# A change to a kernel

A Trainium2 kernel in raw Bass. Each change is traced through the code before it is run; then its result is given, and at the end why.

## The inputs

The reference program's inputs, by name, type and shape:

~~~text
x: float32 [16, 64, 512]
ctx_4096: float32 [16, 64, 512]
L0_attn_Wqkv: float32 [1536, 512]
L0_attn_q_ln_w: float32 [512]
L0_attn_q_ln_b: float32 [512]
L0_attn_k_ln_w: float32 [512]
L0_attn_k_ln_b: float32 [512]
L0_attn_Wout: float32 [512, 512]
L0_xattn_Wq: float32 [4096, 512]
L0_xattn_Wk: float32 [1024, 512]
L0_xattn_Wv: float32 [1024, 512]
L0_xattn_Wd: float32 [512, 4096]
L0_ffn_W_gate: float32 [512, 8]
L0_ffn_b_gate: float32 [8]
L0_ffn_W_e: float32 [8, 512, 512]
L0_ffn_b_e: float32 [8, 512]
~~~

## The kernel

This version passes the check below. Parts that the changes do not touch are left out, as marked.

~~~python
from contextlib import ExitStack
import concourse.bass as bass
from concourse import mybir
F32 = mybir.dt.float32
F32R = mybir.dt.float32r
I32 = mybir.dt.int32
ALU = mybir.AluOpType
ACT = mybir.ActivationFunctionType
AX = mybir.AxisListType
P = 128
B, S, D = 16, 64, 512
TOK = B * S
NT = TOK // P
C = D // P
NH, HD = 32, 16
HPC = P // HD
G, HG, DK = 8, 4, 128
HALF = TOK // 2
TH = NT // 2
E = 8
CLIP = 8.0
EPS = 1e-5
# ... lines 23 to 29 stand in the diff
    def link(self, ins):
        self.k += 1
        ins.then_inc(self.sem, 1)
        self.eng.wait_ge(self.sem, self.base + self.k)
def wait(eng, sem, value):
    if not isinstance(value, int) or value > 0:
        eng.wait_ge(sem, value)
def products(nc, out, lhs, rhs, start=True, stop=True):
    (lh, ll), (rh, rl) = lhs, rhs
# ... lines 39 to 47 stand in the diff
        chain.link(nc.vector.scalar_tensor_tensor(y, t, 1.5, y, ALU.add, ALU.mult))
def self_attention(nc, top, nt, x_rows, x_cols, w_qkv, w_out, ln_cols, alibi_bias, head_rows, ctx_cols, w_q):
    with ExitStack() as ctx:
        def sb(name, shape, dt=F32):
            return ctx.enter_context(nc.sbuf_tensor(name, shape, dt))
        def split(name, shape):
            return sb(name + "_hi", shape, F32R), sb(name + "_lo", shape, F32R)
        def sem(name):
            return ctx.enter_context(nc.semaphore(name))
        x_tok, ident = top["x_tok"], top["ident"]
        raw, wqkv = top["raw"], top["big"]
        wout = split("wout", [P, C, D])
        xt_raw = sb("xt_raw", [P, C, P])
        xt = split("xt", [P, C, P])
        qk_tok = sb("qk_tok", [P, 2, D])
        qk_col = sb("qk_col", [P, 2, C, P])
        k_col = sb("k_col", [P, 2, C, P])
        v_tok = sb("v_tok", [P, 2, D])
        qz = split("qz", [P, C, 2, P])
        kblk = [a[:].rearrange("p c (b h t) -> p c b h t", b=2, h=HPC) for a in top["xt"]]
        v_pair = sb("v_pair", [P, NH // 2, 2, 2, 2, HD], F32R)
        probs = sb("probs", [P, NH, S])
        pt = split("pt", [P, 2, HPC // 2, P])
        att = sb("att", [P, D])
        ot = split("ot", [P, C, P])
        bias = sb("alibi", [P, NH, S])
        heads = sb("heads", [P, HPC])
        lnp = sb("lnp", [P, 4, C])
        st6 = sb("st6", [P, 2, 6])
# ... lines 77 to 82 stand in the diff
            return ctx.enter_context(nc.psum_tensor(name, [P, D], F32))
        R = [ps("aR0"), ps("aR1")]
        SC = [ps("aS0"), ps("aS1")]
        T = [ps("aT0"), ps("aT1")]
        O, Y = ps("aO"), ps("aY")
        OY = [O, Y]
        raw_in = [sem(f"raw_in{i}") for i in range(SLOTS)]
        w_hi = sem("w_hi")
        w_lo = [sem("w_lo_dve"), sem("w_lo_pool")]
        x_in, par_in = sem("x_in"), sem("par_in")
        xt_in, xt_hi, xt_lo = sem("xt_in"), sem("xt_hi"), sem("xt_lo")
        zeroed, ident_z, ident_in = sem("zeroed"), sem("ident_z"), sem("ident_in")
        qkv_done = sem("qkv_done")
        clipped = sem("clipped")
        v_swapped = sem("v_swapped")
        qk_normed = sem("qk_normed")
        qt_done, kt_done = sem("qt_done"), sem("kt_done")
        q_affine, k_affine = sem("q_affine"), sem("k_affine")
        qz_hi, qz_lo = sem("qz_hi"), sem("qz_lo")
        k_hi, k_split = sem("a_k_hi"), sem("k_split")
        kblk_hi, kblk_lo = sem("kblk_hi"), sem("kblk_lo")
        v_hi, v_lo = sem("a_v_hi"), sem("a_v_lo")
        scores_done = sem("scores_done")
        masked = sem("masked")
        row_max = sem("row_max")
        shifted = sem("shifted")
        exp_done = sem("exp_done")
        summed, inverse = sem("summed"), sem("inverse")
        pt_done = sem("pt_done")
        pt_hi, pt_lo = sem("pt_hi"), sem("pt_lo")
        pv_done = sem("pv_done")
        att_out = sem("att_out")
        att_scaled, att_done = sem("att_scaled"), sem("att_done")
# ... lines 116 to 122 stand in the diff
            return v_pair[h * S:(h + 1) * S, :, part, b, h, :]
        block = ctx.enter_context(nc.Block())
        NU = 3 * C + C
        LATER = 2 * C + HG
        BANKS = R + SC
        EARLY = range(NT - 2)
        LATER_AT = {NT - 2: range(0, 4), NT - 1: range(4, 9), NT: range(9, LATER)}
        def weight(n):
            return (wqkv, n) if n < 3 * C else (wout, n - 3 * C)
        @block.sync
        def _(sp):
            sp.dma_start(xt_raw[:], x_cols[0]).then_inc(xt_in, 16)
            for n in range(NU):
                if n >= SLOTS:
# ... lines 137 to 143 stand in the diff
            sp.dma_start(x_tok[:].rearrange("p (t d) -> p t d", t=NT), x_rows).then_inc(x_in, 16)
            def swap_v(n):
                sp.wait_ge(clipped, 3 * n + 3)
                for h in range(2):
                    sp.dma_start(v_tok[h * S:(h + 1) * S, 1, :],
                                 v_tok[(1 - h) * S:(2 - h) * S, 0, :]).then_inc(v_swapped, 16)
            def load_x(n):
                sp.wait_ge(xt_hi, n)
                sp.wait_ge(xt_lo, n)
                sp.dma_start(xt_raw[:], x_cols[n]).then_inc(xt_in, 16)
            def load_later(m):
                src = ctx_cols[m // 2, m % 2] if m < 2 * C else w_q[0, m - 2 * C]
                sp.dma_start(raw[:, m % SLOTS, :], src).then_inc(raw_in[m % SLOTS], 16)
            load_x(1)
            swap_v(0)
            for m in range(SLOTS):
                sp.wait_ge(w_lo[m % 2], (NU - SLOTS + m) // 2 + 1)
                load_later(m)
            with sp.Fori(2, NT) as n:
                load_x(n)
                swap_v(n - 1)
            swap_v(NT - 1)
            for m in range(SLOTS, LATER):
                sp.wait_ge(later_lo, m - SLOTS + 1)
                load_later(m)
        @block.tensor
        def _(pe):
            def project(n, js):
                pe.wait_ge(xt_hi, n + 1)
                pe.wait_ge(xt_lo, n + 1)
                for j in js:
                    wait(pe, clipped, 3 * n + max(j - 1, 0))
                    if isinstance(n, int):
                        for m in range(2):
                            pe.wait_ge(w_lo[m], C * (j + 1) // 2)
# ... lines 179 to 195 left out
            def scores(i, cs):
                if 0 in cs:
                    pe.wait_ge(qz_hi, i + 1)
                    pe.wait_ge(qz_lo, i + 1)
                    pe.wait_ge(kblk_hi, i + 1)
                for c in cs:
                    pe.wait_ge(kblk_lo, 4 * i + c + 1)
                    wait(pe, masked, 4 * i + max(c - 1, 0))
                    for b in range(2):
                        last = products(nc, SC[c % 2][:, :], [a[:, c, b, :] for a in qz],
                                        [a[:, c, b, :, :] for a in kblk], start=(b == 0), stop=(b == 1))
                    last.then_inc(scores_done, 1)
# ... lines 208 to 223 left out
                    pe.wait_ge(v_hi, i + 1)
                    pe.wait_ge(v_lo, 2 * i + 2)
                if c == 1:
                    wait(pe, y_added, i)
                wait(pe, att_out, 4 * i + c - 1)
                for j in range(HPC // 2):
                    cols = OY[c % 2][:, j * P:(j + 1) * P]
                    v = v_pair[:, HPC // 2 * c + j, :, :, :, :]
                    nc.tensor.matmul(cols, pt[1][:, c % 2, j, :], v, start=True, stop=False)
                    last = nc.tensor.matmul(cols, pt[0][:, c % 2, j, :], v, start=False, stop=True)
                last.then_inc(pv_done, 1)
            def turn_att(i):
                pe.wait_ge(att_scaled, i + 1)
                pe.wait_ge(pt_lo, 4 * i + 4)
                for c in range(C):
                    last = nc.tensor.transpose(T[0][:, c * P:(c + 1) * P], att[:, c * P:(c + 1) * P], ident[:])
                last.then_inc(att_done, 1)
            def project_out(i):
                pe.wait_ge(ot_hi, i + 1)
                pe.wait_ge(ot_lo, i + 1)
                pe.wait_ge(att_out, 4 * i + 4)
                for c in range(C):
                    last = products(nc, Y[:, :], [a[:, c, :] for a in ot], [a[:, c, :] for a in wout],
# ... lines 247 to 255 stand in the diff
                if one:
                    turn_q(i + 1)
                if before:
                    project_out(i - 1)
                if two:
                    project(i + 2, (0,))
                turn_probs(i, 0, one)
                turn_probs(i, 1, one)
                if two:
                    project(i + 2, (1,))
                weigh(i, 0)
                turn_probs(i, 2, one)
                weigh(i, 1)
                turn_probs(i, 3, one)
                if two:
                    project(i + 2, (2,))
                weigh(i, 2)
                weigh(i, 3)
            pe.wait_ge(ident_in, 1)
            project(0, range(3))
            turn_k(0)
            turn_q(0)
            project(1, range(3))
            for m in range(2):
                pe.wait_ge(w_lo[m], NU // 2)
# ... lines 281 to 283 left out
            step(NT - 2, two=False)
            step(NT - 1, one=False, two=False)
# ... lines 286 to 291 left out
        def _(act):
# ... lines 293 to 342 left out
            def later(ms):
                for m in ms:
                    act.wait_ge(raw_in[m % SLOTS], 16 * ((NU + m) // SLOTS) + 16)
                    if m == 0:
                        act.wait_ge(qkv_done, 3 * NT)
                    nc.scalar.activation(wqkv[0][:, m, :], raw[:, m % SLOTS, :], ACT.Copy).then_inc(later_hi, 1)
            def step(i, before=True, one=True, two=True):
# ... lines 350 to 352 left out
                if two:
# ... lines 354 to 360 left out
                if not two:
# ... lines 362 to 368 left out
                        spread_k(i + 1, (2 * c, 2 * c + 1))
                if one:
                    spread_v(i + 1)
            split_x(0)
            for n in range(NU):
                act.wait_ge(raw_in[n % SLOTS], 16 * (n // SLOTS) + 16)
                w, at = weight(n)
                nc.scalar.activation(w[0][:, at, :], raw[:, n % SLOTS, :], ACT.Copy).then_inc(w_hi, 1)
            act.wait_ge(par_in, 48)
            act.wait_ge(zeroed, 3)
            split_x(1)
            affine(0, 1)
            split_k(0)
            affine(0, 0)
            spread_q(0)
            spread_k(0, range(HPC))
            spread_v(0)
            step(0, before=False)
            with act.Fori(1, NT - 2) as i:
                step(i)
            step(NT - 2, two=False)
            step(NT - 1, one=False, two=False)
            later(LATER_AT[NT])
            att_hi(NT - 1)
# ... lines 393 to 399 stand in the diff
            def clip_v(n):
                wait(dve, v_hi, n)
                wait(dve, v_lo, 2 * n)
                clip(n, 2, v_tok[:, 0, :])
# ... lines 404 to 413 stand in the diff
                chain.link(last)
                nc.vector.memset(tmp2[:], 0.0)
# ... lines 416 to 423 stand in the diff
                last.then_inc(qk_normed, 1)
            def k_lo(n):
                dve.wait_ge(k_hi, n + 1)
                wait(dve, kblk_lo, 4 * n)
                nc.vector.tensor_tensor(k_col[:, 1, :, :].bitcast(F32R), qk_col[:, 1, :, :], k_col[:, 0, :, :],
                                        ALU.subtract).then_inc(k_split, 1)
            def half(f):
                return slice(f * NH // 2, (f + 1) * NH // 2)
            def mask(i, cs):
                if 0 in cs:
                    wait(dve, pt_done, 4 * i)
                for c in cs:
                    dve.wait_ge(scores_done, 4 * i + c + 1)
                    hs = slice(HPC * c, HPC * (c + 1))
                    nc.vector.scalar_tensor_tensor(probs[:, hs, :], SC[c % 2][:, :].rearrange("p (h k) -> p h k", k=S),
                                                   HD ** -0.5, bias[:, hs, :], ALU.mult, ALU.add).then_inc(masked, 1)
                    if c % 2 == 1:
                        f = c // 2
                        dve.wait_ge(masked, 4 * i + c + 1)
                        nc.vector.tensor_reduce(mx[:, half(f)], probs[:, half(f), :], AX.X, ALU.max).then_inc(row_max, 1)
            def sums(i, f):
                if f == 0:
                    wait(dve, att_scaled, i)
                dve.wait_ge(exp_done, 2 * i + f + 1)
                nc.vector.tensor_reduce(den[:, half(f)], probs[:, half(f), :], AX.X, ALU.add).then_inc(summed, 1)
            def invert(i):
                dve.wait_ge(summed, 2 * i + 2)
                nc.vector.reciprocal(den[:], den[:]).then_inc(inverse, 1)
            def probs_lo(i, c):
                dve.wait_ge(pt_hi, 4 * i + c + 1)
                nc.vector.tensor_tensor(pt[1][:, c % 2, :, :].rearrange("p j t -> p (j t)"), T[1 - c % 2][:, :],
                                        pt[0][:, c % 2, :, :].rearrange("p j t -> p (j t)").bitcast(F32),
                                        ALU.subtract).then_inc(pt_lo, 1)
            def gather(i, c):
# ... lines 458 to 460 left out
                for b in range(2):
                    rows = slice(b * S, (b + 1) * S)
                    parts = OY[c % 2][rows, :].rearrange("p (j x b gd) -> p j b gd x", x=2, b=2, gd=2 * HD)[:, :, b, :, :]
                    last = nc.vector.tensor_reduce(att[rows, c * P:(c + 1) * P].rearrange("p (j gd) -> p j gd", gd=2 * HD),
                                                   parts, AX.X, ALU.add)
                last.then_inc(att_out, 1)
            def att_lo(i):
                dve.wait_ge(ot_hi, i + 1)
                nc.vector.tensor_tensor(ot[1][:].rearrange("p c t -> p (c t)"), T[0][:, :],
                                        ot[0][:].rearrange("p c t -> p (c t)").bitcast(F32),
                                        ALU.subtract).then_inc(ot_lo, 1)
            def add_out(i):
                dve.wait_ge(y_done, i + 1)
                rows = x_tok[:, bass.ds(i * D, D)]
                nc.vector.tensor_tensor(rows, Y[:, :], rows, ALU.add).then_inc(y_added, 1)
            def step(i, before=True, one=True, two=True):
                mask(i, (0, 1))
                if before:
                    att_lo(i - 1)
                mask(i, (2, 3))
                if one:
                    clip_v(i + 1)
                    k_lo(i + 1)
                else:
                    nt.stats(dve, EARLY)
                sums(i, 0)
                if before:
                    add_out(i - 1)
                if two:
                    clip_q(i + 2)
                probs_lo(i, 0)
                probs_lo(i, 1)
# ... lines 493 to 523 stand in the diff
            step(0, before=False)
            with dve.Fori(1, NT - 2) as i:
                step(i)
            step(NT - 2, two=False)
            step(NT - 1, one=False, two=False)
            nt.norm(EARLY)
            att_lo(NT - 1)
            nt.split_lo(dve, EARLY, BANKS)
            add_out(NT - 1)
        @block.gpsimd
        def _(pool):
            def split_x(n):
                pool.wait_ge(xt_hi, n + 1)
                nc.gpsimd.tensor_tensor(xt[1][:], xt_raw[:], xt[0][:].bitcast(F32), ALU.subtract).then_inc(xt_lo, 1)
            def spread_k(n):
                pool.wait_ge(k_split, n + 1)
                wait(pool, scores_done, 4 * n)
                for c in range(C):
                    k = k_col[:, 1, c, :].rearrange("p (b t) -> p b t", b=2).unsqueeze(2)
                    nc.gpsimd.tensor_tensor(kblk[1][:, c, :, :, :], k.broadcast_to([P, 2, HPC, S]),
                                            heads[:].unsqueeze(1).unsqueeze(3).broadcast_to([P, 2, HPC, S]),
                                            ALU.mult).then_inc(kblk_lo, 1)
            def spread_q(n):
                pool.wait_ge(qz_hi, n + 1)
                for b in range(2):
                    cols = slice(b * S, (b + 1) * S)
# ... lines 550 to 555 stand in the diff
                    pool.wait_ge(kblk_lo, 4)
                else:
                    pool.wait_ge(att_scaled, n)
                for h in range(2):
                    for b in range(2):
                        last = nc.gpsimd.tensor_tensor(v_place(1, b, h), v_heads(b, h),
                                                       v_place(0, b, h).bitcast(F32), ALU.subtract)
                    last.then_inc(v_lo, 1)
                    pool.wait_ge(v_lo, 2 * n + h + 1)
            def shift(i, f):
                hf = slice(f * NH // 2, (f + 1) * NH // 2)
                v = probs[:, hf, :]
                pool.wait_ge(row_max, 2 * i + f + 1)
                nc.gpsimd.tensor_tensor(v, v, mx[:, hf].unsqueeze(2).broadcast_to([P, NH // 2, S]),
                                        ALU.subtract).then_inc(shifted, 1)
            def scale(i):
                pool.wait_ge(inverse, i + 1)
                pool.wait_ge(att_out, 4 * i + 4)
                v = att[:].rearrange("p (h d) -> p h d", d=HD)
                nc.gpsimd.tensor_tensor(v, v, den[:].unsqueeze(2).broadcast_to([P, NH, HD]),
                                        ALU.mult).then_inc(att_scaled, 1)
            def later(ms):
                for m in ms:
                    pool.wait_ge(later_hi, m + 1)
                    nc.gpsimd.tensor_tensor(wqkv[1][:, m, :], raw[:, m % SLOTS, :], wqkv[0][:, m, :].bitcast(F32),
                                            ALU.subtract).then_inc(later_lo, 1)
            def step(i, one=True, two=True):
                spread_v(i)
                shift(i, 0)
                if two:
                    split_x(i + 2)
                shift(i, 1)
# ... lines 588 to 596 stand in the diff
                                    pattern=[[-1, P]], channel_multiplier=1).then_inc(ident_in, 1)
            split_x(0)
            for n in range(1, NU, 2):
                pool.wait_ge(w_hi, n + 1)
                w, at = weight(n)
                nc.gpsimd.tensor_tensor(w[1][:, at, :], raw[:, n % SLOTS, :], w[0][:, at, :].bitcast(F32),
                                        ALU.subtract).then_inc(w_lo[1], 1)
                if n < 7:
                    a = (qz[0], qz[1], v_pair)[n // 2]
                    nc.gpsimd.memset(a[:].bitcast(F32), 0.0).then_inc(zeroed, 1)
            split_x(1)
            pool.wait_ge(zeroed, 3)
            pool.wait_ge(par_in, 48)
            spread_q(0)
            spread_k(0)
            step(0)
            with pool.Fori(1, NT - 2) as i:
                step(i)
            step(NT - 2, two=False)
            step(NT - 1, one=False, two=False)
            later(LATER_AT[NT])
class NormTurn:
    def __init__(self, nc, ctx, name, top):
        self.nc, self.x_tok, self.ident, self.xt = nc, top["x_tok"], top["ident"], top["xt"]
        def sb(part, shape):
            return ctx.enter_context(nc.sbuf_tensor(name + part, shape, F32))
        self.st6, self.mv = sb("_st6", [P, NT, 6]), sb("_mv", [P, NT, 2])
        self.rstd, self.tmp = sb("_rstd", [P, NT]), sb("_tmp", [P, NT])
        self.step, self.normed, self.turned, self.hi, self.lo = [
            ctx.enter_context(nc.semaphore(name + part)) for part in ("_step", "_normed", "_turned", "_hi", "_lo")]
# ... lines 627 to 629 left out
    def stats(self, dve, ts):
        nc, chain = self.nc, Chain(dve, self.step, self.steps)
        for t in ts:
            last = nc.vector.bn_stats(self.st6[:, t, :], self.row(t))
        chain.link(last)
        for t in ts:
            last = nc.vector.bn_aggr(self.mv[:, t, :], self.st6[:, t, :])
        chain.link(last)
        self.steps += chain.k
    def invert(self, dve, ts):
        chain, cols = Chain(dve, self.step, self.steps), slice(ts[0], ts[-1] + 1)
        rsqrt(self.nc, chain, self.mv[:, cols, 1], self.rstd[:, cols], self.tmp[:, cols])
        self.steps += chain.k
    def norm(self, ts):
        for t in ts:
            self.nc.vector.tensor_scalar(self.row(t), self.row(t), self.mv[:, t, 0:1], self.rstd[:, t:t + 1],
                                         ALU.subtract, ALU.mult).then_inc(self.normed, 1)
# ... lines 647 to 660 left out
    def split_lo(self, dve, ts, banks):
        for t in ts:
            dve.wait_ge(self.hi, t + 1)
            self.nc.vector.tensor_tensor(self.xt[1][:, :, t * P:(t + 1) * P],
                                         banks[t % len(banks)][:, :].rearrange("p (c t) -> p c t", c=C),
                                         self.xt[0][:, :, t * P:(t + 1) * P].bitcast(F32),
                                         ALU.subtract).then_inc(self.lo, 1)
def cross_attention(nc, top, nt, nt2, w_q, w_kv, w_d, causal_bias, w_e):
    with ExitStack() as ctx:
        def sb(name, shape, dt=F32):
            return ctx.enter_context(nc.sbuf_tensor(name, shape, dt))
        def split(name, shape):
            return sb(name + "_hi", shape, F32R), sb(name + "_lo", shape, F32R)
        def sem(name):
            return ctx.enter_context(nc.semaphore(name))
        x_tok, ident = top["x_tok"], top["ident"]
        raw, xt = top["raw"], top["xt"]
# ... lines 678 to 692 left out
        def ps(name):
            return ctx.enter_context(nc.psum_tensor(name, [P, D], F32))
# ... lines 695 to 701 left out
        w_hi, w_lo = sem("c_w_hi"), sem("c_w_lo")
# ... lines 703 to 723 left out
        def _(sp):
            for n in range(FIRST):
                sp.dma_start(raw[:, n, :], w_kv[0, n]).then_inc(raw_in[n], 16)
            sp.dma_start(mask[:], causal_bias).then_inc(mask_in, 16)
            def stream(g):
                for j in range(PER):
                    if j >= HG and isinstance(g, int) and g == G - 1:
                        return
                    wait(sp, w_lo, unit(g, j) - RING + 1)
                    src = w_d[g, j] if j < HG else w_q[g + 1, j - HG] if j < 2 * HG else w_kv[g + 1, j - 2 * HG]
                    sp.dma_start(raw[:, slot(j)[0], :], src).then_inc(raw_in[slot(j)[0]], 16)
# ... lines 735 to 738 left out
            sp.wait_ge(w_lo, unit(G - 1, HG))
            for e in range(2):
                sp.dma_start(raw[:, e * C:(e + 1) * C, :],
                             w_e[e].rearrange("c p h -> p c h")).then_inc(top["we_in"][e], 16)
        @block.tensor
        def _(pe):
            def project_q(p, g, hf):
                for h in range(HG):
                    wait(pe, w_lo, PER * (g - 1) + FIRST + HG + h + 1)
# ... lines 748 to 759 left out
            def project_k(p, g, hf):
                pe.wait_ge(w_lo, PER * g + 1)
# ... lines 762 to 767 left out
            def project_v(p, g, hf):
                pe.wait_ge(w_lo, PER * g + 2)
# ... lines 770 to 780 left out
            def scores(s, ts):
                pe.wait_ge(q_lo, 4 * s + 4)
                pe.wait_ge(k_lo, s + 1)
                for t in ts:
                    wait(pe, st_out, 4 * s + t - 1)
                    last = products(nc, SC[t % 2][:, :], [a[:, t * P:(t + 1) * P] for a in k],
                                    [a[:, 2 * t:2 * t + 2, :, :] for a in q])
                    last.then_inc(keyed, 1)
# ... lines 789 to 817 left out
            def project_out(s, g, more):
                pe.wait_ge(w_lo, PER * g + FIRST + HG)
# ... lines 820 to 831 left out
            def step(s, g, hf, more=True):
# ... lines 833 to 842 left out
                if more:
                    scores(s + 1, (0, 1))
                    turn_v(s + 1)
                    scores(s + 1, (2, 3))
# ... lines 847 to 854 left out
            scores(0, (0, 1))
            turn_v(0)
            scores(0, (2, 3))
# ... lines 858 to 866 left out
        def _(act):
            def weights_hi(g, js):
                for j in js:
                    if g is None:
                        act.wait_ge(raw_in[j % RING], 16 * (j // RING) + 16)
                        src = raw[:, j % RING, :]
                        dst = wkv[0][:, j, :, :].rearrange("p c d -> p (c d)")
                    else:
                        n, use = slot(j)
                        act.wait_ge(raw_in[n], 16 * (2 * g + use) + 16)
                        src = raw[:, n, :]
# ... lines 878 to 886 left out
                    nc.scalar.activation(dst, src, ACT.Copy).then_inc(w_hi, 1)
# ... lines 888 to 927 left out
            def experts_hi(e):
# ... lines 929 to 931 left out
                for n in range(e * C, (e + 1) * C):
                    nc.scalar.activation(we[0][:, n, :], raw[:, n, :], ACT.Copy).then_inc(top["we_hi"], 1)
# ... lines 934 to 973 left out
        def _(dve):
            def lo(dst, src, hi, done):
                return nc.vector.tensor_tensor(dst, src, hi.bitcast(F32), ALU.subtract).then_inc(done, 1)
# ... lines 977 to 997 left out
            def mask_scores(s):
                wait(dve, pt_done, 2 * s)
                for u in range(2):
                    dve.wait_ge(scores_done, 2 * s + u + 1)
                    rows = probs[:, 2 * u:2 * u + 2, :, :, :].rearrange("p t r b k -> p (t r b) k")
                    nc.vector.scalar_tensor_tensor(rows, T[u][:, :].rearrange("p (n k) -> p n k", k=S), DK ** -0.5,
                                                   mask[:].unsqueeze(1).broadcast_to([P, 2 * HG, S]),
                                                   ALU.mult, ALU.add).then_inc(masked, 1)
# ... lines 1006 to 1009 left out
            def invert(s):
                dve.wait_ge(exp_done, s + 1)
                nc.vector.tensor_reduce(den[:], probs[:].rearrange("p t r b k -> p (t r b) k"), AX.X,
                                        ALU.add).then_inc(summed, 1)
                dve.wait_ge(summed, s + 1)
                nc.vector.reciprocal(den[:], den[:]).then_inc(inverse, 1)
            def add_out(s, hf, ts):
                for t in ts:
                    dve.wait_ge(y_done, 4 * s + t + 1)
                    row = nt.row(hf * TH + t)
                    nc.vector.tensor_tensor(row, R[t % 2][:, :], row, ALU.add).then_inc(y_added, 1)
            def step(s, hf, first=False, more=True):
# ... lines 1022 to 1029 left out
                invert(s)
# ... lines 1031 to 1034 left out
                else:
                    dve.wait_ge(y_added, 4 * s)
                    nt2.stats(dve, EARLY)
# ... lines 1038 to 1040 left out
                else:
                    nt2.invert(dve, EARLY)
# ... lines 1043 to 1050 left out
            nt.stats(dve, LATE)
            nt.invert(dve, LATE)
# ... lines 1053 to 1065 left out
            for t in range(TH - 1):
                add_out(2 * G - 1, 1, [t])
                dve.wait_ge(y_added, 4 * (2 * G - 1) + t + 1)
                nt2.stats(dve, [TH + t])
            add_out(2 * G - 1, 1, [TH - 1])
        @block.gpsimd
        def _(pool):
            def weights_lo(g, js):
                for j in js:
                    pool.wait_ge(w_hi, unit(g, j) + 1)
                    if g is None:
                        n, w, at = j % RING, wkv, j
                    else:
                        n = slot(j)[0]
                        w, at = (wd, j) if j < HG else (wq, j - HG) if j < 2 * HG else (wkv, j - 2 * HG)
                    if w is wd:
                        dst, hi = w[1][:, at, :], w[0][:, at, :]
                    else:
                        dst, hi = [w[m][:, at, :, :].rearrange("p c d -> p (c d)") for m in (1, 0)]
                    nc.gpsimd.tensor_tensor(dst, raw[:, n, :], hi.bitcast(F32), ALU.subtract).then_inc(w_lo, 1)
            def softmax(s):
                v2 = probs[:].rearrange("p t r b k -> p (t r b) k")
                pool.wait_ge(row_max, s + 1)
                nc.gpsimd.tensor_tensor(v2, v2, mx[:].unsqueeze(2).broadcast_to([P, 4 * TH, S]),
                                        ALU.subtract).then_inc(shifted, 1)
                pool.wait_ge(inverse, s + 1)
                nc.gpsimd.tensor_tensor(v2, v2, den[:].unsqueeze(2).broadcast_to([P, 4 * TH, S]),
                                        ALU.mult).then_inc(probs_done, 1)
            def step(s, g, hf):
                softmax(s)
                last = isinstance(g, int) and g == G - 1
                if hf == 0:
                    weights_lo(g, range(HG if last else 2 * HG))
                elif not last:
                    weights_lo(g, range(2 * HG, PER))
            weights_lo(None, range(FIRST))
# ... lines 1102 to 1108 left out
            for n in range(2 * C):
                pool.wait_ge(top["we_hi"], n + 1)
                nc.gpsimd.tensor_tensor(we[1][:, n, :], raw[:, n, :], we[0][:, n, :].bitcast(F32),
                                        ALU.subtract).then_inc(top["we_lo"], 1)
def experts(nc, top, nt, nt_out, w_gate, b_gate, w_e, b_e, before, out):
    with ExitStack() as ctx:
        def sb(name, shape, dt=F32):
            return ctx.enter_context(nc.sbuf_tensor(name, shape, dt))
        def split(name, shape):
            return sb(name + "_hi", shape, F32R), sb(name + "_lo", shape, F32R)
        def sem(name):
            return ctx.enter_context(nc.semaphore(name))
        x_tok = top["x_tok"]
        xt = top["xt"]
        raw = top["raw"][:].rearrange("p (e c) d -> p e c d", e=2)
# ... lines 1124 to 1138 left out
        def ps(name):
            return ctx.enter_context(nc.psum_tensor(name, [P, D], F32))
# ... lines 1141 to 1154 left out
        def _(sp):
            def load(e, par):
                wait(sp, we_lo, C * (e - 1))
                sp.dma_start(raw[:, par, :, :], w_e[e].rearrange("c p h -> p c h")).then_inc(we_in[par], 16)
# ... lines 1159 to 1206 left out
        def _(act):
            def weights_hi(n, par):
                act.wait_ge(we_in[par], 16 * n + 16)
                wait(act, item_done, NT * (2 * n + par - 1))
                for c in range(C):
                    nc.scalar.activation(we[0][:, par, c, :], raw[:, par, c, :], ACT.Copy).then_inc(we_hi, 1)
# ... lines 1213 to 1239 left out
        def _(dve):
            chain = Chain(dve, step_d, 0)
            def bias(e, t):
                dve.wait_ge(item_done, NT * e + t + 1)
                wait(dve, relu_done, NT * e + t - 3)
                nc.vector.tensor_tensor(pre[:, t % 4, :], F[t % 4][:, :], be[:, bass.ds(e * D, D)],
                                        ALU.add).then_inc(biased, 1)
            def add(e, t):
                dve.wait_ge(relu_done, NT * e + t + 1)
                row = nt.row(t)
                nc.vector.tensor_tensor(row, act_out[:, t % 4, :], row, ALU.add).then_inc(added, 1)
# ... lines 1251 to 1253 left out
            def choose():
                dve.wait_ge(gate_done, 1)
                chain.link(nc.vector.tensor_tensor(logits[:], GT[:, 0:NT * E].rearrange("p (t e) -> p t e", e=E),
                                                   bg[:].unsqueeze(1).broadcast_to([P, NT, E]), ALU.add))
# ... lines 1258 to 1260 left out
                chain.link(nc.vector.tensor_tensor(ties[:], other, mine, ALU.is_equal))
                chain.link(nc.vector.tensor_tensor(ties[:], ties[:], pred[:].unsqueeze(1).broadcast_to([P, NT, E, E]),
                                                   ALU.mult))
                chain.link(nc.vector.tensor_tensor(beats[:], beats[:], ties[:], ALU.add))
                chain.link(nc.vector.tensor_reduce(rank[:], beats[:], AX.X, ALU.add))
                nc.vector.tensor_scalar(share[:].rearrange("p (e t) -> p t e", t=NT), rank[:], 1.5, 0.5,
                                        ALU.is_lt, ALU.mult).then_inc(chosen, 1)
                dve.wait_ge(chosen, 1)
            def expert(e, par, last=False):
                pick(e, par)
                for t in range(NT):
                    bias(e, t)
                    if t >= 2:
                        add(e, t - 2)
                    else:
                        add(e - 1, t + NT - 2)
                    if last and t >= 2:
                        dve.wait_ge(added, NT * e + t - 1)
                        nt_out.stats(dve, [t - 2])
                    if last and t == TH + 1:
                        nt_out.invert(dve, range(TH))
                    if last and t == TH + 2:
                        nt_out.norm(range(TH))
            nt.stats(dve, [NT - 1])
            nt.invert(dve, LATE)
# ... lines 1286 to 1288 left out
            nc.vector.tensor_tensor(wg[1][:], wg_raw[:], wg[0][:].bitcast(F32), ALU.subtract).then_inc(wg_lo, 1)
# ... lines 1290 to 1297 left out
            for t in range(4, NT):
                bias(0, t)
                for done in ((0,), (1, 2), (3, 4), (5,))[t - 4]:
                    add(0, done)
# ... lines 1302 to 1308 left out
            add(E - 1, NT - 2)
            dve.wait_ge(added, NT * E - 1)
            nt_out.stats(dve, [NT - 2])
            add(E - 1, NT - 1)
            dve.wait_ge(added, NT * E)
            nt_out.stats(dve, [NT - 1])
            nt_out.invert(dve, range(TH, NT))
            nt_out.norm(range(TH, NT))
        @block.gpsimd
        def _(pool):
            def weights_lo(e, par):
                for c in range(C):
                    pool.wait_ge(we_hi, C * e + c + 1)
                    nc.gpsimd.tensor_tensor(we[1][:, par, c, :], raw[:, par, c, :], we[0][:, par, c, :].bitcast(F32),
                                            ALU.subtract).then_inc(we_lo, 1)
            with pool.Fori(1, E // 2) as n:
                weights_lo(2 * n, 0)
                weights_lo(2 * n + 1, 1)
def program(nc, io, out):
    with ExitStack() as ctx:
        def split(name, shape):
            return [ctx.enter_context(nc.sbuf_tensor(f"{name}_{part}", shape, F32R)) for part in ("hi", "lo")]
        top = {
            "x_tok": ctx.enter_context(nc.sbuf_tensor("x_tok", [P, NT * D], F32)),
            "ident": ctx.enter_context(nc.sbuf_tensor("ident", [P, P], F32)),
            "raw": ctx.enter_context(nc.sbuf_tensor("raw", [P, SLOTS, D], F32)),
            "xt": split("x_cols", [P, C, TOK]),
            "big": split("big", [P, 3 * C, D]),
            "we_in": [ctx.enter_context(nc.semaphore(f"we_in{e}")) for e in range(2)],
            "we_hi": ctx.enter_context(nc.semaphore("we_hi")),
            "we_lo": ctx.enter_context(nc.semaphore("we_lo")),
# ... lines 1340 to 1387 left out
~~~

## The check

Each version is built for the chip and then run in the instruction-level simulator with its race detector on. The run must end, and the outputs must be finite and agree with the reference within bounds. A version can fail by a data race, a semaphore race, a deadlock, NaN or inf, wrong values, a read of memory that it has not written, or a refusal by the build. The simulator fills memory that was never written with NaN and refuses most reads of bytes that still belong to an earlier tile.

## Change 1, to the kernel above

~~~diff
--- before.py
+++ after.py
@@ -23,7 +23,6 @@
 SLOTS = 8
 RING = 5
 RSQRT_MAGIC = 1597463007.0
-RSQRT_OPS = 2 + 3 * 3
 class Chain:
     def __init__(self, eng, sem, base):
         self.eng, self.sem, self.base, self.k = eng, sem, base, 0
@@ -39,9 +38,11 @@
     nc.tensor.matmul(out, ll, rh, start=start, stop=False)
     nc.tensor.matmul(out, lh, rl, start=False, stop=False)
     return nc.tensor.matmul(out, lh, rh, start=False, stop=stop)
+def rsqrt_start(nc, chain, var, y):
+    chain.link(nc.vector.tensor_scalar(var, var, EPS, None, ALU.add))
+    return nc.vector.tensor_scalar(y.bitcast(I32), var.bitcast(I32), -0.5, RSQRT_MAGIC, ALU.mult, ALU.add)
 def rsqrt(nc, chain, var, y, t):
-    chain.link(nc.vector.tensor_scalar(var, var, EPS, None, ALU.add))
-    chain.link(nc.vector.tensor_scalar(y.bitcast(I32), var.bitcast(I32), -0.5, RSQRT_MAGIC, ALU.mult, ALU.add))
+    chain.link(rsqrt_start(nc, chain, var, y))
     for _ in range(3):
         chain.link(nc.vector.tensor_tensor(t, y, y, ALU.mult))
         chain.link(nc.vector.scalar_tensor_tensor(t, t, -0.5, var, ALU.mult, ALU.mult))
@@ -77,6 +78,7 @@
         mv = sb("mv", [P, 2, 2])
         rstd = sb("rstd", [P, 2])
         tmp2 = sb("tmp2", [P, 2])
+        halves = sb("halves", [P, 2, 2])
         mx = sb("mx", [P, NH])
         den = sb("den", [P, NH])
         def ps(name):
@@ -116,7 +118,8 @@
         ot_hi, ot_lo = sem("ot_hi"), sem("ot_lo")
         y_done, y_added = sem("y_done"), sem("y_added")
         later_hi, later_lo = sem("later_hi"), sem("later_lo")
-        step_n = sem("a_step_n")
+        step_0, step_n = sem("a_step_0"), sem("a_step_n")
+        guessed, newton, inverted = sem("guessed"), sem("newton"), sem("inverted")
         def v_heads(b, h):
             return v_tok[h * S:(h + 1) * S, int(h != b), :].rearrange("p (r g d) -> p r g d", g=2, d=HD)[:, :, h, :]
         def v_place(part, b, h):
@@ -137,7 +140,7 @@
                     sp.wait_ge(w_lo[n % 2], (n - SLOTS) // 2 + 1)
                 src = w_qkv[n] if n < 3 * C else w_out[n - 3 * C]
                 sp.dma_start(raw[:, n % SLOTS, :], src).then_inc(raw_in[n % SLOTS], 16)
-                if n == SLOTS - 1:
+                if n == 3 * C - 1:
                     sp.dma_start(lnp[:], ln_cols).then_inc(par_in, 16)
                     sp.dma_start(heads[:], head_rows).then_inc(par_in, 16)
                     sp.dma_start(bias[:], alibi_bias).then_inc(par_in, 16)
@@ -247,9 +250,9 @@
                                     start=(c == 0), stop=(c == C - 1))
                 last.then_inc(y_done, 1)
             def step(i, before=True, one=True, two=True):
+                scores(i, (0, 1))
                 if one:
                     turn_k(i + 1)
-                scores(i, (0, 1))
                 if before:
                     turn_att(i - 1)
                 scores(i, (2, 3))
@@ -393,7 +396,7 @@
             nt.split_hi(act, EARLY, BANKS)
         @block.vector
         def _(dve):
-            STEPS_N = 2 + RSQRT_OPS
+            STEPS_N = 3
             def clip(n, item, dst):
                 dve.wait_ge(qkv_done, 3 * n + item + 1)
                 nc.vector.tensor_scalar(dst, R[item % 2][:, :], CLIP, -CLIP, ALU.min, ALU.max).then_inc(clipped, 1)
@@ -404,10 +407,9 @@
             def clip_q(n):
                 wait(dve, qt_done, n)
                 clip(n, 0, qk_tok[:, 0, :])
-            def stats(n):
+            def stats(n, chain):
                 wait(dve, kt_done, n)
                 clip(n, 1, qk_tok[:, 1, :])
-                chain = Chain(dve, step_n, STEPS_N * n)
                 dve.wait_ge(clipped, 3 * n + 2)
                 for j in range(2):
                     last = nc.vector.bn_stats(st6[:, j, :], qk_tok[:, j, :])
@@ -416,8 +418,8 @@
                 for j in range(2):
                     last = nc.vector.bn_aggr(mv[:, j, :], st6[:, j, :])
                 chain.link(last)
-                return chain
             def norm(n):
+                wait(dve, inverted, n - 1)
                 for j in range(2):
                     last = nc.vector.tensor_scalar(qk_tok[:, j, :], qk_tok[:, j, :], mv[:, j, 0:1], rstd[:, j:j + 1],
                                                    ALU.subtract, ALU.mult)
@@ -493,31 +495,38 @@
                 sums(i, 1)
                 invert(i)
                 if two:
-                    chain = stats(i + 2)
+                    chain = Chain(dve, step_n, STEPS_N * i)
+                    stats(i + 2, chain)
+                    rsqrt_start(nc, chain, mv[:, :, 1], rstd[:]).then_inc(guessed, 1)
                 gather(i, 0)
                 probs_lo(i, 2)
                 gather(i, 1)
                 probs_lo(i, 3)
                 if two:
-                    rsqrt(nc, chain, mv[:, :, 1], rstd[:], tmp2[:])
                     norm(i + 2)
                 elif not one:
                     nt.invert(dve, EARLY)
                 gather(i, 2)
                 gather(i, 3)
-            for n in range(0, NU, 2):
-                dve.wait_ge(w_hi, n + 1)
-                w, at = weight(n)
-                nc.vector.tensor_tensor(w[1][:, at, :], raw[:, n % SLOTS, :], w[0][:, at, :].bitcast(F32),
-                                        ALU.subtract).then_inc(w_lo[0], 1)
+            def weights_lo(ns):
+                for n in ns:
+                    dve.wait_ge(w_hi, n + 1)
+                    w, at = weight(n)
+                    nc.vector.tensor_tensor(w[1][:, at, :], raw[:, n % SLOTS, :], w[0][:, at, :].bitcast(F32),
+                                            ALU.subtract).then_inc(w_lo[0], 1)
+            weights_lo(range(0, 3 * C, 2))
+            chain0 = Chain(dve, step_0, 0)
             clip_q(0)
-            rsqrt(nc, stats(0), mv[:, :, 1], rstd[:], tmp2[:])
+            stats(0, chain0)
+            rsqrt(nc, chain0, mv[:, :, 1], rstd[:], tmp2[:])
             norm(0)
             clip_v(0)
+            weights_lo(range(3 * C, NU, 2))
             dve.wait_ge(zeroed, 3)
             k_lo(0)
             clip_q(1)
-            rsqrt(nc, stats(1), mv[:, :, 1], rstd[:], tmp2[:])
+            stats(1, chain0)
+            rsqrt(nc, chain0, mv[:, :, 1], rstd[:], tmp2[:])
             norm(1)
             dve.wait_ge(par_in, 48)
             dve.wait_ge(x_in, 16)
@@ -550,6 +559,19 @@
                     last = nc.gpsimd.tensor_tensor(qz[1][:, :, b, cols], qk_col[:, 0, :, cols],
                                                    qz[0][:, :, b, cols].bitcast(F32), ALU.subtract)
                 last.then_inc(qz_lo, 1)
+            def invert(n):
+                pool.wait_ge(guessed, n - 1)
+                var, y, t = mv[:, :, 1], rstd[:], tmp2[:]
+                chain = Chain(pool, newton, 12 * (n - 2))
+                chain.link(nc.gpsimd.tensor_tensor(var, var, halves[:, 0, :], ALU.mult))
+                for k in range(3):
+                    chain.link(nc.gpsimd.tensor_tensor(t, y, y, ALU.mult))
+                    chain.link(nc.gpsimd.tensor_tensor(t, t, var, ALU.mult))
+                    chain.link(nc.gpsimd.tensor_tensor(t, t, halves[:, 1, :], ALU.add))
+                    last = nc.gpsimd.tensor_tensor(y, t, y, ALU.mult)
+                    if k < 2:
+                        chain.link(last)
+                last.then_inc(inverted, 1)
             def spread_v(n):
                 pool.wait_ge(v_hi, n + 1)
                 if isinstance(n, int) and n == 0:
@@ -588,9 +610,13 @@
                 if one:
                     spread_k(i + 1)
                     spread_q(i + 1)
-                if not two:
+                if two:
+                    invert(i + 2)
+                else:
                     later(LATER_AT[i])
                 scale(i)
+            nc.gpsimd.memset(halves[:, 0, :], -0.5)
+            nc.gpsimd.memset(halves[:, 1, :], 1.5)
             nc.gpsimd.memset(ident[:], 0.0).then_inc(ident_z, 1)
             pool.wait_ge(ident_z, 1)
             nc.gpsimd.affine_select(out=ident[:], in_=ident[:], compare_op=ALU.not_equal, fill=1.0, base=0,
~~~

### Trace

1. Hunks in order.
- `RSQRT_OPS` is deleted. `rsqrt_start` is split from `rsqrt` (eps add, then bit guess).
- `halves` [P,2,2] and the semaphores `a_step_0`, `guessed`, `newton`, `inverted` are added.
- The parameter DMAs move from n == 7 to n == 11.
- In the PE `step`, `scores(i, (0, 1))` now precedes `turn_k(i + 1)`.
- DVE: `STEPS_N` = 3, `stats` takes a chain, and `norm` waits `inverted`. The loop's Newton steps leave DVE. The low weight parts split into n = 0..10 and n = 12, 14.
- Pool: `invert(n)` on `mv`, `rstd`, `tmp2`, plus two memsets of `halves`.

2. `RSQRT_OPS`: its only printed use was the old `STEPS_N`, now replaced. `NormTurn` counts with `chain.k`. Left-out lines cannot be checked for other uses.

3. Does the refactored `rsqrt` keep its chain count? `rsqrt_start` links the eps add, returns the guess, and the outer `chain.link` links that: 2 + 9 = 11, as before. The inner link is emitted first, so the guess reads `var` after its wait. In the prologue `chain0` runs on `step_0`: stats 2 + rsqrt 11 = 13 for n = 0, then 14..26 for n = 1, because the same object keeps `k`. Counts match.

4. Count on `step_n`. Step i links `bn_stats`, `bn_aggr` and the eps add: 3. The guess increments only `guessed`. Bases are 0 at i = 0, 3 at i = 1, 15 at i = 5. Each wait names exactly the increment just issued by the only incrementing engine, so no other increment can meet it.

5. Count on `newton`. One link for the half scaling, then 4 + 4 + 3 links: 12, with the thirteenth instruction incrementing `inverted`. Base `12 * (n - 2)`: n = 2 gives 0, n = 3 gives 12, n = 7 gives 60. `guessed` waits are `n - 1`: 1 for n = 2, 6 for n = 7; DVE supplies one per step i = 0..5. `norm(n)` waits `inverted >= n - 1`: skipped for n = 0 and 1, then 1..6. Steps 6 and 7 have `two=False` and make none of these. Balanced.

6. Values: var + eps is multiplied by -0.5 once. Then t = y·y, t·(-0.5 var), +1.5, times y, three times. This matches the removed fused form up to rounding. The guess read the unscaled var on DVE, and Pool scales only after `guessed`.

7. Do DVE and Pool collide on `mv`, `rstd` or `tmp2`? In step i DVE memsets `tmp2`, writes `mv`, then `rstd`, then increments `guessed`. The memset has no increment, but it sits ahead of the linked `bn_aggr`, and the Trainium skill's page on PSUM calls the VectorE queue strict FIFO; its vector page warns that FIFO alone does not make a read-after-write safe, and here a semaphore on a later instruction is also waited for. Pool's writes follow `guessed`. DVE returns to these bytes in `norm`, after `inverted`. The last Pool instruction waits for the preceding links, so `inverted` covers every access. The next `bn_aggr` follows that `norm`. `norm` reads `mv[:, j, 0:1]`, which Pool never writes.

8. Is `halves` ready? The two memsets carry no increment. They precede `memset(ident).then_inc(ident_z, 1)` and `pool.wait_ge(ident_z, 1)` on the same engine. The hazard stated for GpSimd concerns partitions another core wrote; here each core reads its own partitions. The first read comes in step 0, after many further semaphore waits. All 4 columns are written before it.

9. Legality: Pool operands are all fp32 SBUF [P,2] views; `mv[:, :, 1]` has step 2 and matches `halves[:, 0, :]` in shape. None is PSUM. `halves` takes 16 bytes, and four semaphores bring this block to about 60.

10. Parameter DMAs: still three increments, 48, on `par_in`; n = 11 lies inside the 16-trip loop. The readers wait 48 later. SP reaches n = 11 after `w_lo[1] >= 2`, which Pool supplies without parameters. No blockage.

11. Does splitting the low weight parts deadlock the prologue? DVE's first part brings `w_lo[0]` to 6. PE `project(0, j)` needs 2, 4, 6 of each. SP at n = 12 and 14 needs `w_lo[0]` 3 and 4. Pool runs its odd units to 8 on `w_hi` alone, and the ACT high parts need only raw data. Then `clip_q(0)`, `stats(0)` and `clip_v(0)` need `qkv_done` 1, 2, 3, with `project(0, 2)` waiting on `clipped` 1. All arrive. Units 12 and 14 follow, giving `w_lo[0]` = 8, which PE wants only after `project(1)`. `project(1)` waits for `clipped` 3 and 4. The 4 is `clip_q(1)`, behind `k_lo(0)`, which needs ACT's `split_k(0)`; that needs `turn_k(0)`, issued before `project(1)`. SP's `load_x(1)` does not wait for the last low parts. Closed.

12. Are raw slots 4 and 6 reused too early? `load_later(4)` waits `w_lo[0] >= (8 + 4)//2 + 1` = 7, and `load_later(6)` waits 8: the moved units themselves.

13. PE reorder. Does `scores(i, (0, 1))` need something `turn_k` waited for? Its own waits are `qz_hi`, `qz_lo`, `kblk_hi` at i + 1, `kblk_lo` 4i + c + 1, and `masked` 4i. At i = 1, `masked` 4 frees both SC banks. Pool made `kblk_lo` and `qz_lo` in step i - 1, before `invert`. `turn_k` still stands ahead of `turn_att`; its body is left out, but delaying it cannot release its own bank sooner. DVE's `mask(i, (0, 1))` needs `pt_done` 4i, from the previous PE step, so `turn_k` is not needed first.

14. Loop deadlock with `inverted`? DVE in step i stops at `norm(i + 2)`, after `probs_lo(i, 3)`. Pool must pass `spread_k(i + 1)`, `spread_q(i + 1)` and `guessed`. `k_split` i + 2 was issued earlier by DVE, which has also passed `scores_done` 4i + 4 in `mask(i, (2, 3))`. `qz_hi` i + 2 comes from ACT after `turn_q(i + 1)`, whose input is the previous step's `norm(i + 1)`. ACT's exact order is left out. However, DVE has passed `probs_lo(i, 3)`, so all `pt_hi` of step i exist, and even PE's `weigh(i, 3)` needs `att_out` 4i + 2, given by `gather(i, 1)` before `norm`. No printed predecessor needs `gather(i, 2)` or `scale(i)`.

15. The other direction: `guessed` for step i needs `clip` of K for i + 2, hence `project(i + 2, (1,))`, hence `xt_lo` i + 3 from Pool's `split_x(i + 2)`, which precedes `invert`. `scale(i)` then waits for `att_out` 4i + 4, supplied by DVE after `norm`. The next PE `turn_att(i)` waits for `att_scaled` i + 1 only in step i + 1. No cycle appears.

16. Weighing: no printed fault is found. The riskiest access is Pool's in-place Newton work on `rstd` and `mv` shared with DVE, closed by `pool.wait_ge(guessed, n - 1)` and `wait(dve, inverted, n - 1)`. The remaining risk lies in the ACT order and the left-out `turn_k`. The forecast is a pass.

Verdict before the run: it passes the check (chance of passing: 86 in 100).

### Result

The version passed the check.

## Why change 1 passed

A near version deadlocked:

~~~text
DeadlockException: Deadlock detected!
simulate(): machine quiescent with 14 timeline(s) still parked — deadlock:
  The program has branches, so an instruction said to be still to come may never run.
  Core 0: PE is stuck at I-245 (EventSemaphore, just before kernel.py:39): w_lo_dve (Sem128) is 6 and must be >= 8. Everything found on this core that adds to it has run; DVE I-1302 (TensorTensor, kernel.py:512) is the last in program order.
  Core 0: SP is stuck at I-96 (DMACopy, kernel.py:156): w_lo_dve (Sem128) is 6 and must be >= 7. Everything found on this core that adds to it 
~~~

From that version to this one (the hunks that bear on the fault; 11 others are left out):

~~~diff
--- before.py
+++ after.py
@@ -513,12 +516,16 @@
                                             ALU.subtract).then_inc(w_lo[0], 1)
             weights_lo(range(0, 3 * C, 2))
+            chain0 = Chain(dve, step_0, 0)
             clip_q(0)
-            rsqrt(nc, stats(0), mv[:, :, 1], rstd[:], tmp2[:])
+            stats(0, chain0)
+            rsqrt(nc, chain0, mv[:, :, 1], rstd[:], tmp2[:])
             norm(0)
             clip_v(0)
+            weights_lo(range(3 * C, NU, 2))
             dve.wait_ge(zeroed, 3)
             k_lo(0)
             clip_q(1)
-            rsqrt(nc, stats(1), mv[:, :, 1], rstd[:], tmp2[:])
+            stats(1, chain0)
+            rsqrt(nc, chain0, mv[:, :, 1], rstd[:], tmp2[:])
             norm(1)
             dve.wait_ge(par_in, 48)
~~~

The easiest place to break was the split of DVE's low weight parts. `weights_lo(range(0, 3 * C, 2))` covers n = 0, 2, 4, 6, 8, 10 and brings `w_lo[0]` to 6. Units 12 and 14 come only from `weights_lo(range(3 * C, NU, 2))`, after `clip_v(0)`, and bring it to 8.

The near version has the first call but lacks the second. Its message shows `w_lo_dve` at 6, with its last increment already run. PE is parked on 8, which is `pe.wait_ge(w_lo[m], NU // 2)`. SP is parked on 7, which is `(NU - SLOTS + m) // 2 + 1` at m = 4 in front of `load_later(4)`. The code and the message decide this: a count that no remaining instruction can raise never meets its wait.

The second call also sits at a safe point. It needs `w_hi` 13 and 15, and ACT's weight loop needs only the loads. SP's loads of n = 12 and 14 need `w_lo[0]` at 3 and 4, which the first call supplies. `project(0, ...)` needs only 2, 4 and 6.

The Newton steps moved to Pool hold through `pool.wait_ge(guessed, n - 1)` and `wait(dve, inverted, n - 1)`: six increments of each meet waits 1 to 6. The printed hunk of the near version still passes `stats(0)` and `stats(1)` to `rsqrt` as chains, and its other differing hunks are left out, so its message says nothing about the moved steps. Behaviour on the chip is not run.

The trace in hindsight. The forecast was right. Step 11 decided it: the first part gives 6, units 12 and 14 give 8, and PE needs 8 only after `project(1)`. Step 12 added that `load_later(4)` needs 7 and `load_later(6)` needs 8, the waits that the lost call leaves open.

Recounted: 13 and 26 on `step_0`, 3 per step on `step_n`, 12 per turn on `newton`, waits 1 to 6 on `guessed` and `inverted`, 60 semaphores in the block.

Step 13 rested on the left-out body of `turn_k`, and step 14 on ACT's left-out order. The pass settles both doubts for the simulator; it does not settle them for the chip.

To carry over. When one loop of producers is split so that part runs later, add up the increments of all parts and compare the total with every wait on that semaphore, then check that no wait before the later part needs its counts.
